# A change to a kernel

A Trainium2 kernel in raw Bass. Each change is traced through the code before it is run; then its result is given, and at the end why.

## The inputs

From the reference program:

~~~python
kernel_name = 'mk_xattn_ffn_d2_seqx_r8_4fec8c'
~~~

The reference program's inputs, by name, type and shape:

~~~text
x: float32 [4, 256, 256]
ctx_2048: float32 [4, 256, 256]
L0_ffn_gate_weight: float32 [64, 256]
L0_ffn_gate_up_proj: float32 [64, 192, 256]
L0_ffn_down_proj: float32 [64, 256, 96]
L1_ffn_w1: float32 [1024, 256]
L1_ffn_b1: float32 [1024]
L1_ffn_ln_g: float32 [1024]
L1_ffn_ln_b: float32 [1024]
L1_ffn_w2: float32 [256, 1024]
L1_ffn_b2: float32 [256]
~~~

## The kernel

This version passes the check below. Parts that the changes do not touch are left out, as marked.

~~~python
from contextlib import ExitStack
import concourse.bass as bass
from concourse import mybir
F32 = mybir.dt.float32
BF16 = mybir.dt.bfloat16
I32 = mybir.dt.int32
U32 = mybir.dt.uint32
ALU = mybir.AluOpType
ACT = mybir.ActivationFunctionType
AX = mybir.AxisListType
P = 128
BATCH, SEQ, D = 4, 256, 256
TOKENS = BATCH * SEQ
TILES = TOKENS // P
TPB = SEQ // P
KB = D // P
EXPERTS, INTER, TOPK = 64, 96, 4
HEADS = 16
HD = D // HEADS
INNER = 1024
IC = INNER // P
SLOTS = 96
MAIN = EXPERTS * SLOTS
SPILL_CHUNK = (TOKENS - SLOTS) // 8
SPILL = TOKENS - SLOTS
SPILL_CHUNKS = SPILL // SPILL_CHUNK
ALL_SLOTS = MAIN + EXPERTS * SPILL
EW = KB * 2 * INTER + D
KEY_TURN = 4
CTX_TURN = 2
CTX_FREE = 12
KEY_FREE = 24
AT = {'o0_copy': 6, 'o1_turn': 0, 'o1_add': 0, 'x3_stats': 1, 'x3_root': 1, 'x3_quant': 2, 'x3_turn': 3, 'x3_turned': 3, 'up': 4, 'inner': 4, 'acts': 5, 'h_stats': 6, 'h_root': 6, 'h_rstd': 7, 'h_norm': 7, 'h_sq': 10, 'h_largest': 10, 'h_quant': 11, 'h_turn': 0, 'h_turned': 0, 'down': 1, 'finish': 2, 'combine': 6, 'q_root': 6, 'q_norm': 8, 'q_rest1': 9, 'q_rest2': 10, 'q_part0': 8, 'q_part1': 9, 'q_part2': 10, 'q_turn': 11, 'q_copy_v': 11, 'q_copy_s': 11, 'o0_turn': 7, 'o0_add': 8, 'g_combine': 0, 'g_root': 0, 'g_norm': 1, 'g_part0': 1, 'g_turn': 4, 'g_copy': 3}
WEIGHT_TURN = 6
WEIGHT_FREE = 40
LATE_LOADS = 4
EARLY = 48
XBUF = 8
LEAD = 4
UNROLL = 8
FP8_MAX = 448.0
EXP_MASK = 0x7F800000
FP8_ROUND = 1.5 * 2.0 ** 20
FP8_LEAST = 2.0 ** -6
EXP_LN = "natural_log_exp_and_others"
SILU = "silu_and_others"
INT_ROUND = 1.5 * 2.0 ** 23
NEG = -30720.0
LN_EPS = 1e-5
PARTS = 6
SROWS = PARTS * HD
UNITS = [(0, [4 * u + i for i in range(4)]) for u in range(4)] + \
        [(1, [2 * u, 2 * u + 1]) for u in range(8)]
def build(nc, x_in, ctx_in, gate_in, wgu_in, wdn_in, w1_in, b1_in, g_in, lb_in, w2_in, b2_in, out):
    with ExitStack() as stack:
        def sb(name, shape, dt=F32):
            return stack.enter_context(nc.sbuf_tensor(name, shape, dt))
        sems = {}
        def sem(name):
            if name not in sems:
                sems[name] = stack.enter_context(nc.semaphore(name))
            return sems[name]
        xs = nc.dram_tensor("slot_rows", [ALL_SLOTS, D], F32, kind="Internal").ap()
        ys = nc.dram_tensor("expert_rows", [ALL_SLOTS, D], F32, kind="Internal").ap()
        bank = [stack.enter_context(nc.psum_tensor(f"bank{i}", [P, 512], F32)) for i in range(8)]
        arena = sb("arena", [P, EXPERTS * EW])
        def carve(start):
            at = [start]
            def take(n, dt=F32):
                floats = n if dt == F32 else n // 2
                a, at[0] = at[0], at[0] + floats
                assert at[0] <= EXPERTS * EW
                v = arena[:, a:a + floats]
                return v if dt == F32 else v.bitcast(dt)
            return take
        take = carve(EARLY * EW)
        ctx_a = take(TILES * D)
        cv = take(TILES * D)
        cm = take(TILES * D)
        xn = take(TPB * D)
        xv = take(TPB * D)
        xm = take(TPB * D)
        x1nT = take(TPB * KB * P)
        xq = take(TPB * D, BF16)
        xqT = take(KB * SEQ, BF16)
        wqT = take(KB * SEQ, BF16)
        wq = take(TILES * D, BF16)
        take = carve(0)
        ctx_c = take(TILES * D)
# ... lines 90 to 92 left out
        KT = [take(HEADS * SEQ, BF16) for _ in range(BATCH)]
# ... lines 94 to 100 left out
        QT = take(TPB * HEADS * P, BF16)
# ... lines 102 to 110 left out
        VE = take(TPB * D)
        VO = take(TPB * D)
# ... lines 113 to 192 left out
        GROUPS = [(0, 0, 1), (0, 1, 2)] + [(b, 0, TPB) for b in range(1, BATCH)]
        block = stack.enter_context(nc.Block())
        def bf(ap):
            return ap.bitcast(BF16)
# ... lines 197 to 207 left out
            def load_experts(lo, hi, name):
                dst = arena[:, lo * EW:hi * EW].rearrange("p (e w) -> p e w", w=EW)
                sp.dma_start(dst[:, :, 0:KB * 2 * INTER], wgu_in[:, lo:hi, :]).then_inc(sem(name), 16)
                sp.dma_start(dst[0:INTER, :, KB * 2 * INTER:EW], wdn_in[:, lo:hi, :]).then_inc(sem(name), 16)
# ... lines 212 to 413 left out
        def _(pe):
# ... lines 415 to 514 left out
            def turn_hidden(e, u, again):
                pe.wait_ge(sem("h_ready"), e + 1)
                if again:
                    pe.wait_ge(sem("hT_copied"), e - 1)
                pe.transpose(bank[4 + u % 2][0:INTER, 0:SLOTS], he[0:SLOTS, u % 2, :], ident_f[0:SLOTS, 0:SLOTS]) \
                    .then_inc(sem("hT_ready"), 1)
            def down(e, u, again):
                pe.wait_ge(sem("hT_copied"), e + 1)
                if again:
                    pe.wait_ge(sem("y_copied"), e - 1)
                pe.matmul(bank[6 + u % 2][0:SLOTS, 0:D], hTe[:, u % 2, :],
                          arena[0:INTER, bass.ds(e * EW + KB * 2 * INTER, D)], start=True, stop=True) \
                    .then_inc(sem("y_done"), 1)
            STEPS = (turn_rows, gate_up, turn_hidden, down)
# ... lines 529 to 589 left out
            U = len(UNITS)
            def turn_queries(b, g):
                if b == 0:
                    pe.wait_ge(sem("q_parts"), 3 * (g // 2 + 1))
                elif g == 0:
                    pe.wait_ge(sem("q_parts"), 3 * (b + 2))
                if g >= 2:
                    pe.wait_ge(sem(f"qT_copied{g % 2}"), 2 * b + 1)
                for h in range(8):
                    ins = pe.transpose(bf(bank[5 + g % 2][0:SROWS, :])[:, h * P:(h + 1) * P],
                                       Qv[:, g // 2, (g % 2) * 8 + h, :], ident_b[:])
                ins.then_inc(sem("qT_ready"), 1)
            def scores(b, u):
                qt, heads = UNITS[u]
                nk = (qt + 1) * P
                if u in (0, 4):
                    for i in range(2):
                        pe.wait_ge(sem(f"qT_copied{i}"), 2 * b + qt + 1)
                if b * U + u >= 2:
                    pe.wait_ge(sem("exp_done"), b * U + u - 1)
                for i, h in enumerate(heads):
                    o = bank[u % 2][:, i * nk:(i + 1) * nk]
                    pe.matmul(o, QT[0:SROWS, (qt * HEADS + h) * P:(qt * HEADS + h + 1) * P],
                              KT[b][0:SROWS, h * SEQ:h * SEQ + nk], start=True, stop=False)
                    ins = pe.matmul(o[:, qt * P:nk], ident_b[:], mask_b[:], start=False, stop=True)
                ins.then_inc(sem("scores_ready"), 1)
            def turn_probs(b, u):
                pe.wait_ge(sem("exp_done"), b * U + u + 1)
                if b * U + u >= 2:
                    pe.wait_ge(sem("pT_copied"), b * U + u - 1)
                for i in range(4):
                    ins = pe.transpose(bank[2 + u % 2][:, i * P:(i + 1) * P], Pb[u % 2][:, i * P:(i + 1) * P],
                                       ident_f[:])
                ins.then_inc(sem("pT_ready"), 1)
# ... lines 624 to 640 left out
                ins.then_inc(sem("pv_done"), 1)
            def turn_back(b, qt):
                pe.wait_ge(sem("oT_copied"), TPB * b + qt + 1)
                if qt == 1 and b < BATCH - 1:
                    pe.wait_ge(sem("qT_copied1"), 2 * (b + 2))
                if qt == 0 and b >= 1:
                    pe.wait_ge(sem("x3qT_copied"), b)
                for k in range(KB):
                    ins = pe.transpose(bank[7 - qt][:, k * P:(k + 1) * P], oTs[:, k * P:(k + 1) * P], ident_f[:])
                ins.then_inc(sem("o_ready"), 1)
            def turn_x3(c):
                pe.wait_ge(sem("x3q_ready"), c + 1)
                if c >= 1:
                    pe.wait_ge(sem("h2qT_copied"), TPB * c)
                for n in range(TPB * KB):
                    ins = pe.transpose(bf(bank[7][:, 0:256])[:, n * P:(n + 1) * P], x3q[:, n * P:(n + 1) * P],
                                       ident_b[:])
                ins.then_inc(sem("x3qT_ready"), 1)
            def up(c, j):
                t = c * TPB + j
                pe.wait_ge(sem("x3qT_copied"), c + 1)
                if j == 0 and c >= 1:
                    pe.wait_ge(sem("out_ready"), TPB * c)
                if j == 1:
                    pe.wait_ge(sem("z_done"), 2 * t)
                for n in range(2):
                    for k in range(KB):
                        ins = pe.matmul(bank[5 + n][:, :], x3qT[:, (j * KB + k) * P:(j * KB + k + 1) * P],
                                        w1q[:, k * INNER + n * 512:k * INNER + (n + 1) * 512],
                                        start=(k == 0), stop=(k == KB - 1))
                ins.then_inc(sem("up_ready"), 1)
            def turn_inner(c, j):
                t = c * TPB + j
                pe.wait_ge(sem("h2q_ready"), c + 1)
                if j == 0 and c + 1 < BATCH:
                    pe.wait_ge(sem("x3_ready"), TPB * (c + 1) + 1)
                if j == 1:
                    pe.wait_ge(sem("h2qT_copied"), t)
                for k in range(IC):
                    ins = pe.transpose(bf(bank[7][:, :])[:, k * P:(k + 1) * P],
                                       h2q[:, j * INNER + k * P:j * INNER + (k + 1) * P], ident_b[:])
                ins.then_inc(sem("h2qT_ready"), 1)
            def down(c):
                if c + 2 < BATCH:
                    pe.wait_ge(sem("qT_copied0"), 2 * (c + 3))
                for j in range(TPB):
                    pe.wait_ge(sem("h2qT_copied"), c * TPB + j + 1)
                    for k in range(IC):
                        ins = pe.matmul(bank[5][:, j * D:(j + 1) * D],
                                        h2qT[:, (j * IC + k) * P:(j * IC + k + 1) * P],
                                        w2q[:, k * D:(k + 1) * D], start=(k == 0), stop=(k == IC - 1))
                ins.then_inc(sem("down_ready"), 1)
            turn_queries(0, 0)
            turn_queries(0, 1)
            for i in range(BATCH + 2):
                att, ffn, nxt, end = i < BATCH, 1 <= i <= BATCH, i + 1 < BATCH, i >= 2
                for s in range(U + 2):
                    if att and s == AT["o0_turn"]:
                        turn_back(i, 0)
                    if i == 0 and s == AT["g_turn"]:
                        turn_queries(0, 2)
                        turn_queries(0, 3)
                    if att and s < U:
                        scores(i, s)
                    if nxt and 0 <= s - AT["q_turn"] < TPB:
                        turn_queries(i + 1, 2 * (s - AT["q_turn"]))
                        turn_queries(i + 1, 2 * (s - AT["q_turn"]) + 1)
                    if ffn and s == AT["o1_turn"]:
                        turn_back(i - 1, 1)
                    if end and 0 <= s - AT["h_turn"] < TPB:
                        turn_inner(i - 2, s - AT["h_turn"])
                    if att and 1 <= s <= U:
                        turn_probs(i, s - 1)
                    if att and s >= 2:
                        weigh_values(i, s - 2)
                    if end and s == AT["down"]:
                        down(i - 2)
                    if ffn and s == AT["x3_turn"]:
                        turn_x3(i - 1)
                    if ffn and 0 <= s - AT["up"] < TPB:
                        up(i - 1, s - AT["up"])
        @block.scalar
        def _(act):
            copy = act.copy
            act.wait_ge(sem("var1_ready"), 1)
            act.activation(rstd[:], rstd[:], ACT.Sqrt).then_inc(sem("std1_ready"), 1)
            act.wait_ge(sem("wrec_ready"), 1)
            cvb = cv.rearrange("p (b d) -> p b d", d=P)
            cxb = ctx_a.rearrange("p (b d) -> p b d", d=P)
            for i in range(BATCH + 1):
                if 1 <= i:
                    act.wait_ge(sem("var2_ready"), i)
                    act.activation(rstd[:, (i - 1) * TPB:i * TPB], rstd[:, (i - 1) * TPB:i * TPB], ACT.Sqrt) \
                        .then_inc(sem("std2_ready"), 1)
                for b in ((0, 1) if i == 0 else (i + 1,)):
                    if b < BATCH:
                        for n in range(b * TPB * KB, (b + 1) * TPB * KB):
                            ins = act.activation(cvb[:, n, :], cxb[:, n, :], ACT.Copy, scale=wrec[:, n:n + 1])
                        ins.then_inc(sem("ctx_scaled"), 1)
                if i < BATCH:
                    act.wait_ge(sem("wqT_ready"), i + 1)
                    if i >= 1:
                        act.wait_ge(sem("fp8_product"), TPB * i)
                    act.copy(wqT, bf(bank[1][:, 0:256])).then_inc(sem("wqT_copied"), 1)
                    act.wait_ge(sem("xqT_ready"), i + 1)
                    act.copy(xqT, bf(bank[2][:, 0:256])).then_inc(sem("xqT_copied"), 1)
                if 1 <= i:
                    act.wait_ge(sem("x1nT_ready"), i)
                    if i >= 2:
                        act.wait_ge(sem("logits_ready"), i - 1)
                    act.copy(x1nT, bank[5][:]).then_inc(sem("x1nT_copied"), 1)
            act.wait_ge(sem("nmax_ready"), 1)
            for t in range(TILES):
                if t >= 1:
                    act.wait_ge(sem("z_ready"), t)
                act.activation(ej[:], logits[:, t, :], ACT.Exp, bias=nmax[:, t:t + 1], scale=1.0,
                               accum_out=zsum[:, t:t + 1]).then_inc(sem("z_ready"), 1)
            act.activation(top4[:], top4[:], ACT.Exp).then_inc(sem("z_ready"), 1)
            def copy_rows(e, u, again):
                act.wait_ge(sem("xT_ready"), e + 1)
                if again:
                    act.wait_ge(sem("gu_ready"), e - 1)
                act.copy(xeT[:, u % 2, :], bank[u % 2][:, 0:KB * SLOTS]).then_inc(sem("xT_copied"), 1)
            def silu(e, u, again):
                act.wait_ge(sem("gu_ready"), e + 1)
                if again:
                    act.wait_ge(sem("h_ready"), e - 1)
                act.activation(sg[0:SLOTS, u % 2, :], bank[2 + u % 2][0:SLOTS, 0:INTER], ACT.Silu) \
                    .then_inc(sem("silu_ready"), 1)
            STEPS = (copy_rows, silu)
            for s in range(UNROLL):
                for lag, step in enumerate(STEPS):
                    if s >= lag:
                        step(s - lag, s - lag, s - lag >= 2)
            with act.Fori(1, EXPERTS // UNROLL) as turn:
                for u in range(UNROLL):
                    for lag, step in enumerate(STEPS):
# ... lines 778 to 786 left out
                    act.wait_ge(sem("spill_xT"), i + 1)
                    act.copy(spill_xT, bank[0][:, 0:KB * n]).then_inc(sem("spill_xT_copied"), 1)
                    act.wait_ge(sem("spill_gu"), i + 1)
                    act.activation(spill_sg, bank[2][0:n, 0:INTER], ACT.Silu).then_inc(sem("spill_silu"), 1)
            U = len(UNITS)
            Qv = Q6.rearrange("p (r c d) -> p r c d", c=PARTS, d=HD)
            rooted = [0]
            def root(out, var, scale, bias):
                act.activation(out, var, ACT.Ln, scale=scale, bias=bias).then_inc(sem("act_chain"), 1)
                rooted[0] += 1
                act.wait_ge(sem("act_chain"), rooted[0])
                return act.activation(out, out, ACT.Exp, scale=-0.5)
            def exps(b, u):
                qt, heads = UNITS[u]
                nk = (qt + 1) * P
                act.wait_ge(sem("snm_ready"), b * U + u + 1)
                if b * U + u >= 2:
                    act.wait_ge(sem("pT_ready"), b * U + u - 1)
                for i, h in enumerate(heads):
                    c = qt * HEADS + h
                    ins = act.activation(Pb[u % 2][:, i * nk:(i + 1) * nk], bank[u % 2][:, i * nk:(i + 1) * nk],
                                         ACT.Exp, bias=snm[:, c:c + 1], scale=1.0,
                                         accum_out=ssum[:, c:c + 1])
                ins.then_inc(sem("exp_done"), 1)
            def query_root(g):
                b, lo, hi = GROUPS[g]
                act.wait_ge(sem("q_var"), g + 1)
                root(qv[:, 1, lo:hi], qmv[:, lo:hi, 1], float(HD), eps[:, 1:2]).then_inc(sem("q_rooted"), 1)
            def query_parts(g, n):
                b, lo, hi = GROUPS[g]
                x2v = x2n.rearrange("p (r d) -> p r d", d=HD)
                qrv = qr.rearrange("p (r d) -> p r d", d=HD)
                act.wait_ge(sem("q_rest"), 3 * g + n + 1)
                if n == 0 and b >= 1:
                    act.wait_ge(sem("qT_ready"), 4 * b)
                first, last = ((0, 3), (3, 5), (5, 6))[n]
                rows = slice(lo * HEADS, hi * HEADS)
                src = (x2v if n == 0 else qrv)[:, rows, :].unsqueeze(2) \
                    .to_broadcast([P, (hi - lo) * HEADS, last - first, HD])
                act.copy(Qv[:, rows, first:last, :], src).then_inc(sem("q_parts"), 1)
            def copy_queries(b, g):
                act.wait_ge(sem("qT_ready"), 4 * b + g + 1)
                if g == 0 and b >= 1:
                    act.wait_ge(sem("scores_ready"), U * b)
                o = ((g // 2) * HEADS + (g % 2) * 8) * P
                act.copy(QT[0:SROWS, o:o + 8 * P], bf(bank[5 + g % 2][0:SROWS, :])) \
                    .then_inc(sem(f"qT_copied{g % 2}"), 1)
            act.preload_act_table_set(EXP_LN)
            act.wait_ge(sem("eps_made"), 2)
            query_root(0)
            for n in range(3):
                query_parts(0, n)
            copy_queries(0, 0)
            for i in range(BATCH + 2):
                att, ffn, nxt, end = i < BATCH, 1 <= i <= BATCH, i + 1 < BATCH, i >= 2
                c = i - 1
                for s in range(U + 2):
                    if att and s < U:
                        exps(i, s)
                    if i == 0 and s == AT["g_root"]:
                        query_root(1)
                    for n in range(3):
                        if i == 0 and s == AT["g_part0"] + n:
                            query_parts(1, n)
                    if i == 0 and s == AT["g_copy"]:
                        copy_queries(0, 2)
                    if end and 0 <= s - AT["h_turned"] < TPB:
                        j = s - AT["h_turned"]
                        act.wait_ge(sem("h2qT_ready"), (c - 1) * TPB + j + 1)
                        if c >= 2:
                            act.wait_ge(sem("down_ready"), c - 1)
                        act.copy(h2qT[:, j * INNER:(j + 1) * INNER], bf(bank[7][:, :])) \
                            .then_inc(sem("h2qT_copied"), 1)
                    if ffn and s == AT["x3_root"]:
                        act.wait_ge(sem("x3_var"), c + 1)
                        root(xv2[:, 1, :], xv2[:, 0, :], 1.0, 0.0).then_inc(sem("x3_rooted"), 1)
                    if ffn and s == AT["x3_turned"]:
                        act.wait_ge(sem("x3qT_ready"), c + 1)
                        act.copy(x3qT, bf(bank[7][:, 0:256])).then_inc(sem("x3qT_copied"), 1)
                    if ffn and s == AT["acts"]:
                        act.preload_act_table_set(SILU)
                        for j in range(TPB):
                            act.wait_ge(sem("z_done"), 2 * (c * TPB + j + 1))
                            act.activation(hb[:, j, :], hb[:, j, :], ACT.Silu).then_inc(sem("silu_done"), 1)
                        for j in range(TPB):
                            act.wait_ge(sem("silu_done"), c * TPB + j + 1)
                            act.activation(hb[:, j, :], hb[:, j, :], ACT.Gelu).then_inc(sem("gelu_done"), 1)
                        act.preload_act_table_set(EXP_LN)
                    if nxt and s == AT["q_root"]:
                        query_root(i + 2)
                    if ffn and s == AT["h_root"]:
                        act.wait_ge(sem("h_var"), c + 1)
                        root(hv[:, 1, :], hmv[:, :, 1], 1.0, eps[:, 0:1]).then_inc(sem("h_rooted"), 1)
                    if ffn and s == AT["h_norm"]:
                        act.wait_ge(sem("h_rstd"), c + 1)
                        act.activation(hb[:, 1, :], hb[:, 1, :], ACT.Identity, scale=hv[:, 1, 1:2],
                                       bias=nbias[:, 0:1]).then_inc(sem("hn_ready"), 1)
                    if nxt and s == AT["q_part0"]:
                        query_parts(i + 2, 0)
                    if nxt and s == AT["q_part1"]:
                        query_parts(i + 2, 1)
                    if ffn and s == AT["h_sq"]:
                        for j in range(TPB):
                            act.wait_ge(sem(f"affine{j}_done"), c + 1)
                            act.activation(sqj, hb[:, j, :], ACT.Square, accum_out=hsq[:, j:j + 1]) \
                                .then_inc(sem("h_sq"), 1)
                            act.wait_ge(sem("h_sq"), c * TPB + j + 1)
                        root(hv[:, 4, :], hsq[:], 1.0 / INNER, eps[:, 0:1]).then_inc(sem("h_rms"), 1)
                    if nxt and s == AT["q_part2"]:
                        query_parts(i + 2, 2)
                    if nxt and 0 <= s - AT["q_copy_s"] < TPB:
                        copy_queries(i + 1, 2 * (s - AT["q_copy_s"]))
        @block.vector
        def _(dve):
            seq = [0]
            def then(ins):
                seq[0] += 1
                ins.then_inc(sem("dve_chain"), 1)
                dve.wait_ge(sem("dve_chain"), seq[0])
            def later(ins):
                seq[0] += 1
                ins.then_inc(sem("dve_chain"), 1)
            dve.wait_ge(sem("x_loaded"), 16)
            for t in range(TILES):
                ins = dve.bn_stats(stats[:, t, :], x[:, t, :])
            then(ins)
            for t in range(TILES):
                ins = dve.bn_aggr(mv[:, t, :], stats[:, t, :])
            then(ins)
            dve.tensor_scalar(rstd[:], mv[:, :, 1], LN_EPS, None, ALU.add).then_inc(sem("var1_ready"), 1)
            dve.wait_ge(sem("ctx_loaded"), 16)
            cx = ctx_a.rearrange("p (b d) -> p b d", d=P)
            dve.tensor_reduce(cmax[:], cx, AX.X, ALU.max, apply_absolute_value=True).then_inc(sem("cmax_ready"), 1)
            dve.wait_ge(sem("std1_ready"), 1)
            then(dve.reciprocal(rstd[:], rstd[:]))
            dve.wait_ge(sem("cmax_turned"), 1)
            then(dve.tensor_reduce(cmax1[:], bank[0][0:TILES * KB, 0:P], AX.X, ALU.max))
            dve.tensor_copy(cmaxb[:], cmax1[:].to_broadcast([TILES * KB, P])).then_inc(sem("cmaxb_ready"), 1)
            dve.wait_ge(sem("cmax_spread"), 1)
            then(dve.tensor_scalar(wsafe[:], bank[0][:, P:P + TILES * KB], 1e-6, None, ALU.max))
            then(dve.reciprocal(wrec[:], wsafe[:]))
            dve.tensor_scalar(wrec[:], wrec[:], FP8_MAX, None, ALU.mult).then_inc(sem("wrec_ready"), 1)
            then(dve.tensor_scalar(wsafe[:], wsafe[:], 1.0 / FP8_MAX, None, ALU.mult))
            def steps(v, m):
                then(dve.tensor_scalar(m.bitcast(I32), v.bitcast(I32), EXP_MASK, None, ALU.bitwise_and))
                return dve.tensor_scalar(m, m, FP8_LEAST, FP8_ROUND, ALU.max, ALU.mult)
            def ctx_steps(b):
                o = b * TPB * D
                dve.wait_ge(sem("ctx_scaled"), b + 1)
                steps(cv[:, o:o + TPB * D], cm[:, o:o + TPB * D]).then_inc(sem("ctx_steps"), 1)
            xnb = xn.rearrange("p (b d) -> p b d", d=P)
            def quantize(b):
                for j in range(TPB):
                    t = b * TPB + j
                    ins = dve.tensor_scalar(xn[:, j * D:(j + 1) * D], x[:, t, :], mv[:, t, 0:1], rstd[:, t:t + 1],
                                            ALU.subtract, ALU.mult)
                then(ins)
                then(dve.tensor_reduce(xsafe[:], xnb, AX.X, ALU.max, apply_absolute_value=True))
                then(dve.tensor_scalar(xsafe[:], xsafe[:], 1e-4, None, ALU.max))
                then(dve.reciprocal(xrec[:], xsafe[:]))
                then(dve.tensor_scalar(xrec[:], xrec[:], FP8_MAX, None, ALU.mult))
                then(dve.tensor_tensor(xv.rearrange("p (b d) -> p b d", d=P), xnb,
                                       xrec[:].unsqueeze(2).to_broadcast([P, TPB * KB, P]), ALU.mult))
                then(steps(xv, xm))
                then(dve.tensor_tensor(xv, xv, xm, ALU.add))
                if b >= 1:
                    dve.wait_ge(sem("xqT_ready"), b)
                dve.tensor_tensor(xq, xv, xm, ALU.subtract).then_inc(sem("xq_ready"), 1)
# ... lines 955 to 1073 left out
            def copy_y(e, u, again):
                dve.wait_ge(sem("y_done"), e + 1)
                if not isinstance(e, int):
                    dve.wait_ge(sem(f"y_stored{u % 4}"), (e - u % 4) * 4)
                elif e >= 4:
                    dve.wait_ge(sem(f"y_stored{u % 4}"), 16 * (e // 4))
                dve.tensor_copy(ye[0:SLOTS, u % 4, :], bank[6 + u % 2][0:SLOTS, 0:D]).then_inc(sem("y_copied"), 1)
            STEPS = (None, hidden, copy_hidden, copy_y)
# ... lines 1082 to 1151 left out
            U = len(UNITS)
# ... lines 1153 to 1155 left out
            def refine(est, var, tmp):
                then(dve.scalar_tensor_tensor(out=tmp, in0=est, scalar=-0.5, in1=est, op0=ALU.mult, op1=ALU.mult))
                then(dve.tensor_tensor(tmp, tmp, var, ALU.mult))
                return dve.scalar_tensor_tensor(out=est, in0=tmp, scalar=1.5, in1=est, op0=ALU.add, op1=ALU.mult)
            def combine(g):
                b, lo, hi = GROUPS[g]
                for j in range(lo, hi):
                    dve.wait_ge(sem(f"y_here{j}"), b + 1)
                    dve.wait_ge(sem(f"y_gathered{j}"), 16 * TOPK * (b + 1))
                for k in range(TOPK):
                    for j in range(lo, hi):
                        t, n = b * TPB + j, j * TOPK + k
                        ins = dve.scalar_tensor_tensor(out=x[:, t, :], in0=yg[:, n * D:(n + 1) * D],
                                                       scalar=comb[:, t, k:k + 1], in1=x[:, t, :],
                                                       op0=ALU.mult, op1=ALU.add)
                        if k == TOPK - 1:
                            ins.then_inc(sem("combined"), 1)
                        elif j == hi - 1:
                            then(ins)
                dve.wait_ge(sem("combined"), TPB * b + hi)
                stat_rows(b, qmv, "q_var", g + 1, lo, hi)
# ... lines 1177 to 1187 left out
            def norm_queries(g):
                b, lo, hi = GROUPS[g]
                later(dve.tensor_scalar(qv[:, 0, lo:hi], qmv[:, lo:hi, 1], LN_EPS, float(HD), ALU.add, ALU.mult))
                dve.wait_ge(sem("q_rooted"), g + 1)
                then(refine(qv[:, 1, lo:hi], qv[:, 0, lo:hi], qv[:, 2, lo:hi]))
                if b >= 1:
                    dve.wait_ge(sem("q_parts"), 3 * g)
                for j in range(lo, hi):
                    ins = dve.tensor_scalar(x2n[:, j * D:(j + 1) * D], x[:, b * TPB + j, :], qmv[:, j, 0:1],
                                            qv[:, 1, j:j + 1], ALU.subtract, ALU.mult)
                ins.then_inc(sem("q_rest"), 1)
                dve.wait_ge(sem("q_rest"), 3 * g + 1)
            def rest(g, n):
                b, lo, hi = GROUPS[g]
                rows = slice(lo * HEADS, hi * HEADS)
                dve.wait_ge(sem("q_parts"), 3 * g + n)
                dve.tensor_tensor(qrv[:, rows, :], (x2v if n == 1 else qrv)[:, rows, :],
                                  Qv[:, rows, 0 if n == 1 else 3, :], ALU.subtract).then_inc(sem("q_rest"), 1)
                dve.wait_ge(sem("q_rest"), 3 * g + n + 1)
            def copy_queries(b, g):
                dve.wait_ge(sem("qT_ready"), 4 * b + g + 1)
                o = ((g // 2) * HEADS + (g % 2) * 8) * P
                dve.tensor_copy(QT[0:SROWS, o:o + 8 * P], bf(bank[5 + g % 2][0:SROWS, :])) \
                    .then_inc(sem(f"qT_copied{g % 2}"), 1)
            def largest(b, u):
                qt, heads = UNITS[u]
                c, nh = qt * HEADS + heads[0], len(heads)
                dve.wait_ge(sem("scores_ready"), b * U + u + 1)
                dve.tensor_reduce(snm[:, c:c + nh], bank[u % 2][:].rearrange("p (h k) -> p h k", h=nh),
                                  AX.X, ALU.max, negate=True).then_inc(sem("snm_ready"), 1)
            def copy_probs(b, u):
                dve.wait_ge(sem("pT_ready"), b * U + u + 1)
                if b * U + u >= 2:
                    dve.wait_ge(sem("pv_done"), b * U + u - 1)
                dve.tensor_copy(PTb[u % 2], bank[2 + u % 2][:]).then_inc(sem("pT_copied"), 1)
            def copy_out(b, qt):
                dve.wait_ge(sem("pv_done"), b * U + (4 if qt == 0 else U))
                if TPB * b + qt >= 1:
                    dve.wait_ge(sem("o_ready"), TPB * b + qt)
                dve.tensor_copy(oTs, bank[4][:, 0:D]).then_inc(sem("oT_copied"), 1)
            def add_attention(b, qt):
                t = b * TPB + qt
                dve.wait_ge(sem("exp_done"), b * U + (4 if qt == 0 else U))
                then(dve.reciprocal(sinv[:], ssum[:, qt * HEADS:(qt + 1) * HEADS]))
                dve.wait_ge(sem("o_ready"), t + 1)
                then(dve.tensor_tensor(on.rearrange("p (h d) -> p h d", d=HD),
                                       bank[7 - qt][:, 0:D].rearrange("p (h d) -> p h d", d=HD),
                                       sinv[:].unsqueeze(2).to_broadcast([P, HEADS, HD]), ALU.mult))
                dve.tensor_tensor(x[:, t, :], x[:, t, :], on, ALU.add).then_inc(sem("x3_ready"), 1)
                dve.wait_ge(sem("x3_ready"), t + 1)
            def steps_of(sc, big, rms):
# ... lines 1239 to 1241 left out
                then(dve.tensor_tensor(sc[:, 3, :], sc[:, 3, :], rms, ALU.mult))
            def x3_stats(c):
                stat_rows(c, xmv, None)
                then(dve.tensor_scalar(xv2[:, 0, 0:TPB], xmv[:, :, 1], LN_EPS, None, ALU.add))
                then(dve.reciprocal(xv2[:, 3, 0:TPB], xv2[:, 0, 0:TPB]))
                then(dve.tensor_tensor(xv2[:, 3, 0:TPB], xv2[:, 3, 0:TPB], xmv[:, :, 1], ALU.mult))
                dve.tensor_scalar(xv2[:, 0, TPB:2 * TPB], xv2[:, 3, 0:TPB], LN_EPS, None, ALU.add) \
                    .then_inc(sem("x3_var"), 1)
                dve.wait_ge(sem("x3_var"), c + 1)
            def x3_quant(c):
                dve.wait_ge(sem("x3_rooted"), c + 1)
                then(refine(xv2[:, 1, :], xv2[:, 0, :], xv2[:, 2, :]))
                for j in range(TPB):
                    ins = dve.tensor_scalar(x3n[:, j * D:(j + 1) * D], x[:, c * TPB + j, :], xmv[:, j, 0:1],
                                            xv2[:, 1, j:j + 1], ALU.subtract, ALU.mult)
                then(ins)
                then(dve.tensor_reduce(xsc[:, 0, :], x3n.rearrange("p (j d) -> p j d", j=TPB), AX.X, ALU.max,
                                       apply_absolute_value=True))
                steps_of(xsc, xsc[:, 0, :], xv2[:, 1, TPB:2 * TPB])
                for j in range(TPB):
                    ins = dve.tensor_scalar(x3n[:, j * D:(j + 1) * D], x3n[:, j * D:(j + 1) * D],
                                            xsc[:, 3, j:j + 1], INT_ROUND, ALU.mult, ALU.add)
                then(ins)
                dve.tensor_scalar(x3q, x3n, INT_ROUND, 127.0, ALU.subtract, ALU.min).then_inc(sem("x3q_ready"), 1)
                later(dve.tensor_scalar(xsc[:, 4, :], xsc[:, 2, :], winv[:, 0:1], None, ALU.mult))
            def inner(c, j):
                t = c * TPB + j
                dve.wait_ge(sem("up_ready"), t + 1)
                dve.wait_ge(sem("dve_chain"), seq[0])
                for n in range(2):
                    dve.scalar_tensor_tensor(out=hb[:, j, n * 512:(n + 1) * 512], in0=bank[5 + n][:, :],
                                             scalar=xsc[:, 4, j:j + 1], in1=b1b[:, n * 512:(n + 1) * 512],
                                             op0=ALU.mult, op1=ALU.add).then_inc(sem("z_done"), 1)
            def inner_stats(c):
                for j in range(TPB):
                    dve.wait_ge(sem("gelu_done"), c * TPB + j + 1)
                    for n in range(2):
                        ins = dve.bn_stats(st2[:, 2 * j + n, :], hb[:, j, n * 512:(n + 1) * 512])
                then(ins)
                dve.bn_aggr(hmv[:, 0, :], st2[:, 0:2, :])
                dve.bn_aggr(hmv[:, 1, :], st2[:, 2:4, :]).then_inc(sem("h_var"), 1)
                dve.wait_ge(sem("h_var"), c + 1)
                later(dve.tensor_scalar(hv[:, 0, :], hmv[:, :, 1], LN_EPS, None, ALU.add))
            def inner_rstd(c):
                dve.wait_ge(sem("h_rooted"), c + 1)
                then(refine(hv[:, 1, :], hv[:, 0, :], hv[:, 2, :]))
                dve.scalar_tensor_tensor(out=nbias[:], in0=hmv[:, 1, 0:1], scalar=-1.0, in1=hv[:, 1, 1:2],
                                         op0=ALU.mult, op1=ALU.mult).then_inc(sem("h_rstd"), 1)
                then(dve.scalar_tensor_tensor(out=hb[:, 0, :], in0=hb[:, 0, :], scalar=hmv[:, 0, 0:1], in1=lgb,
                                              op0=ALU.subtract, op1=ALU.mult))
                dve.scalar_tensor_tensor(out=hb[:, 0, :], in0=hb[:, 0, :], scalar=hv[:, 1, 0:1], in1=lbb,
                                         op0=ALU.mult, op1=ALU.add).then_inc(sem("affine0_done"), 1)
                dve.wait_ge(sem("affine0_done"), c + 1)
            def inner_largest(c):
                dve.wait_ge(sem("affine1_done"), c + 1)
                then(dve.tensor_reduce(hsc[:, 0, :], hb, AX.X, ALU.max, apply_absolute_value=True))
            def inner_quant(c):
                dve.wait_ge(sem("h_rms"), c + 1)
                then(dve.tensor_scalar(hv[:, 3, :], hsq[:], 1.0 / INNER, LN_EPS, ALU.mult, ALU.add))
                then(refine(hv[:, 4, :], hv[:, 3, :], hv[:, 5, :]))
                steps_of(hsc, hsc[:, 0, :], hv[:, 4, :])
                for j in range(TPB):
                    ins = dve.tensor_scalar(hb[:, j, :], hb[:, j, :], hsc[:, 3, j:j + 1], INT_ROUND,
                                            ALU.mult, ALU.add)
                then(ins)
                if c >= 1:
                    dve.wait_ge(sem("h2qT_ready"), TPB * c)
                dve.tensor_scalar(h2q, hb.rearrange("p j n -> p (j n)"), INT_ROUND, 127.0, ALU.subtract, ALU.min) \
                    .then_inc(sem("h2q_ready"), 1)
                later(dve.tensor_scalar(hsc[:, 4, :], hsc[:, 2, :], winv[:, 1:2], None, ALU.mult))
            def finish(c):
                dve.wait_ge(sem("x3_biased"), c + 1)
                dve.wait_ge(sem("down_ready"), c + 1)
                dve.wait_ge(sem("dve_chain"), seq[0])
                for j in range(TPB):
                    t = c * TPB + j
                    dve.scalar_tensor_tensor(out=x[:, t, :], in0=bank[5][:, j * D:(j + 1) * D],
                                             scalar=hsc[:, 4, j:j + 1], in1=x[:, t, :],
                                             op0=ALU.mult, op1=ALU.add).then_inc(sem("out_ready"), 1)
            combine(0)
            norm_queries(0)
            rest(0, 1)
            rest(0, 2)
            copy_queries(0, 1)
            dve.wait_ge(sem("ffn_loaded"), 16 * 4)
            for i in range(BATCH + 2):
                att, ffn, nxt, end = i < BATCH, 1 <= i <= BATCH, i + 1 < BATCH, i >= 2
                for s in range(U + 2):
                    if att and s < U:
                        largest(i, s)
                    if i == 0 and s == AT["g_combine"]:
                        combine(1)
                    if i == 0 and s == AT["g_norm"]:
                        norm_queries(1)
                    for n in (1, 2):
                        if i == 0 and s == AT["g_part0"] + n:
                            rest(1, n)
                    if i == 0 and s == AT["g_copy"]:
                        copy_queries(0, 3)
                    if att and s == AT["o0_copy"]:
                        copy_out(i, 0)
                    if att and 1 <= s <= U:
                        copy_probs(i, s - 1)
                    if ffn and s == AT["o1_add"]:
                        add_attention(i - 1, 1)
                    if ffn and s == AT["x3_stats"]:
                        x3_stats(i - 1)
                    if end and s == AT["finish"]:
                        finish(i - 2)
                    if ffn and s == AT["x3_quant"]:
                        x3_quant(i - 1)
                    if ffn and 0 <= s - AT["inner"] < TPB:
                        inner(i - 1, s - AT["inner"])
                    if nxt and s == AT["combine"]:
                        combine(i + 2)
                    if ffn and s == AT["h_stats"]:
                        inner_stats(i - 1)
                    if att and s == AT["o0_add"]:
                        add_attention(i, 0)
                    if ffn and s == AT["h_rstd"]:
                        inner_rstd(i - 1)
                    if nxt and s == AT["q_norm"]:
                        norm_queries(i + 2)
                    if nxt and s == AT["q_rest1"]:
                        rest(i + 2, 1)
                    if nxt and s == AT["q_rest2"]:
                        rest(i + 2, 2)
                    if ffn and s == AT["h_largest"]:
                        inner_largest(i - 1)
                    if nxt and 0 <= s - AT["q_copy_v"] < TPB:
                        copy_queries(i + 1, 2 * (s - AT["q_copy_v"]) + 1)
                    if ffn and s == AT["h_quant"]:
                        inner_quant(i - 1)
                if att:
                    copy_out(i, 1)
_INS = ["x", "ctx_2048", "L0_ffn_gate_weight", "L0_ffn_gate_up_proj", "L0_ffn_down_proj",
        "L1_ffn_w1", "L1_ffn_b1", "L1_ffn_ln_g", "L1_ffn_ln_b", "L1_ffn_w2", "L1_ffn_b2"]
def kernel(**inputs):
    import numpy as _np
    import concourse.bacc as _bacc
    from concourse.bass_utils import run_bass_kernel_spmd as _run
    a = {n: _np.asarray(inputs[n]) for n in _INS}
    a["L0_ffn_gate_weight"] = a["L0_ffn_gate_weight"].reshape(EXPERTS, KB, P).transpose(2, 1, 0)
    a["L0_ffn_gate_up_proj"] = a["L0_ffn_gate_up_proj"].reshape(EXPERTS, 2 * INTER, KB, P) \
        .transpose(3, 0, 2, 1).reshape(P, EXPERTS, KB * 2 * INTER)
    a["L0_ffn_down_proj"] = a["L0_ffn_down_proj"].transpose(2, 0, 1)
    a["L1_ffn_w1"] = a["L1_ffn_w1"].reshape(INNER, KB, P).transpose(2, 1, 0)
    a["L1_ffn_w2"] = a["L1_ffn_w2"].reshape(D, IC, P).transpose(2, 1, 0)
    nc = _bacc.Bacc("TRN2", target_bir_lowering=False, num_devices=1)
    arrays, args = {}, []
    for name in _INS:
        arrays[f"in_{name}"] = _np.ascontiguousarray(a[name])
        args.append(nc.dram_tensor(f"in_{name}", arrays[f"in_{name}"].shape, F32, kind="ExternalInput").ap())
    out = nc.dram_tensor("out_0", (BATCH, SEQ, D), F32, kind="ExternalOutput").ap()
    build(nc, *args, out)
    r = _run(nc, [arrays], core_ids=[0])
    return r.results[0]["out_0"]
~~~

## The check

Each version is built for the chip and then run in the instruction-level simulator with its race detector on. The run must end, and the outputs must be finite and agree with the reference within bounds. A version can fail by a data race, a semaphore race, a deadlock, NaN or inf, wrong values, a read of memory that it has not written, or a refusal by the build. The simulator fills memory that was never written with NaN and refuses most reads of bytes that still belong to an earlier tile.

## Change 1, to the kernel above

~~~diff
--- before.py
+++ after.py
@@ -30,7 +30,7 @@
 CTX_TURN = 2
 CTX_FREE = 12
 KEY_FREE = 24
-AT = {'o0_copy': 6, 'o1_turn': 0, 'o1_add': 0, 'x3_stats': 1, 'x3_root': 1, 'x3_quant': 2, 'x3_turn': 3, 'x3_turned': 3, 'up': 4, 'inner': 4, 'acts': 5, 'h_stats': 6, 'h_root': 6, 'h_rstd': 7, 'h_norm': 7, 'h_sq': 10, 'h_largest': 10, 'h_quant': 11, 'h_turn': 0, 'h_turned': 0, 'down': 1, 'finish': 2, 'combine': 6, 'q_root': 6, 'q_norm': 8, 'q_rest1': 9, 'q_rest2': 10, 'q_part0': 8, 'q_part1': 9, 'q_part2': 10, 'q_turn': 11, 'q_copy_v': 11, 'q_copy_s': 11, 'o0_turn': 7, 'o0_add': 8, 'g_combine': 0, 'g_root': 0, 'g_norm': 1, 'g_part0': 1, 'g_turn': 4, 'g_copy': 3}
+AT = {'o0_copy': 13, 'o1_turn': 1, 'o1_add': 1, 'x3_stats': 3, 'x3_root': 3, 'x3_quant': 5, 'x3_turn': 7, 'x3_turned': 7, 'up': 9, 'inner': 9, 'acts': 11, 'h_stats': 13, 'h_root': 13, 'h_rstd': 15, 'h_norm': 15, 'h_sq': 21, 'h_largest': 21, 'h_quant': 23, 'h_turn': 1, 'h_turned': 1, 'down': 3, 'finish': 5, 'combine': 13, 'q_root': 13, 'q_norm': 17, 'q_rest1': 19, 'q_rest2': 21, 'q_part0': 17, 'q_part1': 19, 'q_part2': 21, 'q_turn': 23, 'q_copy_v': 23, 'q_copy_s': 23, 'o0_turn': 13, 'o0_add': 17, 'g_combine': 1, 'g_root': 1, 'g_norm': 3, 'g_part0': 3, 'g_turn': 9, 'g_copy': 7}
 WEIGHT_TURN = 6
 WEIGHT_FREE = 40
 LATE_LOADS = 4
@@ -694,31 +694,32 @@
             turn_queries(0, 1)
             for i in range(BATCH + 2):
                 att, ffn, nxt, end = i < BATCH, 1 <= i <= BATCH, i + 1 < BATCH, i >= 2
-                for s in range(U + 2):
-                    if att and s == AT["o0_turn"]:
+                for h in range(2 * (U + 2)):
+                    s, early = h // 2, h % 2 == 0
+                    if att and h == AT["o0_turn"]:
                         turn_back(i, 0)
-                    if i == 0 and s == AT["g_turn"]:
+                    if i == 0 and h == AT["g_turn"]:
                         turn_queries(0, 2)
                         turn_queries(0, 3)
-                    if att and s < U:
+                    if att and early and s < U:
                         scores(i, s)
-                    if nxt and 0 <= s - AT["q_turn"] < TPB:
-                        turn_queries(i + 1, 2 * (s - AT["q_turn"]))
-                        turn_queries(i + 1, 2 * (s - AT["q_turn"]) + 1)
-                    if ffn and s == AT["o1_turn"]:
+                    if nxt and h - AT["q_turn"] in (0, 2):
+                        turn_queries(i + 1, 2 * ((h - AT["q_turn"]) // 2))
+                        turn_queries(i + 1, 2 * ((h - AT["q_turn"]) // 2) + 1)
+                    if ffn and h == AT["o1_turn"]:
                         turn_back(i - 1, 1)
-                    if end and 0 <= s - AT["h_turn"] < TPB:
-                        turn_inner(i - 2, s - AT["h_turn"])
-                    if att and 1 <= s <= U:
+                    if end and h - AT["h_turn"] in (0, 2):
+                        turn_inner(i - 2, (h - AT["h_turn"]) // 2)
+                    if att and not early and 1 <= s <= U:
                         turn_probs(i, s - 1)
-                    if att and s >= 2:
+                    if att and not early and s >= 2:
                         weigh_values(i, s - 2)
-                    if end and s == AT["down"]:
+                    if end and h == AT["down"]:
                         down(i - 2)
-                    if ffn and s == AT["x3_turn"]:
+                    if ffn and h == AT["x3_turn"]:
                         turn_x3(i - 1)
-                    if ffn and 0 <= s - AT["up"] < TPB:
-                        up(i - 1, s - AT["up"])
+                    if ffn and h - AT["up"] in (0, 2):
+                        up(i - 1, (h - AT["up"]) // 2)
         @block.scalar
         def _(act):
             copy = act.copy
@@ -840,30 +841,31 @@
             for i in range(BATCH + 2):
                 att, ffn, nxt, end = i < BATCH, 1 <= i <= BATCH, i + 1 < BATCH, i >= 2
                 c = i - 1
-                for s in range(U + 2):
-                    if att and s < U:
+                for h in range(2 * (U + 2)):
+                    s, early = h // 2, h % 2 == 0
+                    if att and early and s < U:
                         exps(i, s)
-                    if i == 0 and s == AT["g_root"]:
+                    if i == 0 and h == AT["g_root"]:
                         query_root(1)
                     for n in range(3):
-                        if i == 0 and s == AT["g_part0"] + n:
+                        if i == 0 and h == AT["g_part0"] + n:
                             query_parts(1, n)
-                    if i == 0 and s == AT["g_copy"]:
+                    if i == 0 and h == AT["g_copy"]:
                         copy_queries(0, 2)
-                    if end and 0 <= s - AT["h_turned"] < TPB:
-                        j = s - AT["h_turned"]
+                    if end and h - AT["h_turned"] in (0, 2):
+                        j = (h - AT["h_turned"]) // 2
                         act.wait_ge(sem("h2qT_ready"), (c - 1) * TPB + j + 1)
                         if c >= 2:
                             act.wait_ge(sem("down_ready"), c - 1)
                         act.copy(h2qT[:, j * INNER:(j + 1) * INNER], bf(bank[7][:, :])) \
                             .then_inc(sem("h2qT_copied"), 1)
-                    if ffn and s == AT["x3_root"]:
+                    if ffn and h == AT["x3_root"]:
                         act.wait_ge(sem("x3_var"), c + 1)
                         root(xv2[:, 1, :], xv2[:, 0, :], 1.0, 0.0).then_inc(sem("x3_rooted"), 1)
-                    if ffn and s == AT["x3_turned"]:
+                    if ffn and h == AT["x3_turned"]:
                         act.wait_ge(sem("x3qT_ready"), c + 1)
                         act.copy(x3qT, bf(bank[7][:, 0:256])).then_inc(sem("x3qT_copied"), 1)
-                    if ffn and s == AT["acts"]:
+                    if ffn and h == AT["acts"]:
                         act.preload_act_table_set(SILU)
                         for j in range(TPB):
                             act.wait_ge(sem("z_done"), 2 * (c * TPB + j + 1))
@@ -872,30 +874,30 @@
                             act.wait_ge(sem("silu_done"), c * TPB + j + 1)
                             act.activation(hb[:, j, :], hb[:, j, :], ACT.Gelu).then_inc(sem("gelu_done"), 1)
                         act.preload_act_table_set(EXP_LN)
-                    if nxt and s == AT["q_root"]:
+                    if nxt and h == AT["q_root"]:
                         query_root(i + 2)
-                    if ffn and s == AT["h_root"]:
+                    if ffn and h == AT["h_root"]:
                         act.wait_ge(sem("h_var"), c + 1)
                         root(hv[:, 1, :], hmv[:, :, 1], 1.0, eps[:, 0:1]).then_inc(sem("h_rooted"), 1)
-                    if ffn and s == AT["h_norm"]:
+                    if ffn and h == AT["h_norm"]:
                         act.wait_ge(sem("h_rstd"), c + 1)
                         act.activation(hb[:, 1, :], hb[:, 1, :], ACT.Identity, scale=hv[:, 1, 1:2],
                                        bias=nbias[:, 0:1]).then_inc(sem("hn_ready"), 1)
-                    if nxt and s == AT["q_part0"]:
+                    if nxt and h == AT["q_part0"]:
                         query_parts(i + 2, 0)
-                    if nxt and s == AT["q_part1"]:
+                    if nxt and h == AT["q_part1"]:
                         query_parts(i + 2, 1)
-                    if ffn and s == AT["h_sq"]:
+                    if ffn and h == AT["h_sq"]:
                         for j in range(TPB):
                             act.wait_ge(sem(f"affine{j}_done"), c + 1)
                             act.activation(sqj, hb[:, j, :], ACT.Square, accum_out=hsq[:, j:j + 1]) \
                                 .then_inc(sem("h_sq"), 1)
                             act.wait_ge(sem("h_sq"), c * TPB + j + 1)
                         root(hv[:, 4, :], hsq[:], 1.0 / INNER, eps[:, 0:1]).then_inc(sem("h_rms"), 1)
-                    if nxt and s == AT["q_part2"]:
+                    if nxt and h == AT["q_part2"]:
                         query_parts(i + 2, 2)
-                    if nxt and 0 <= s - AT["q_copy_s"] < TPB:
-                        copy_queries(i + 1, 2 * (s - AT["q_copy_s"]))
+                    if nxt and h - AT["q_copy_s"] in (0, 2):
+                        copy_queries(i + 1, 2 * ((h - AT["q_copy_s"]) // 2))
         @block.vector
         def _(dve):
             seq = [0]
@@ -1326,51 +1328,52 @@
             dve.wait_ge(sem("ffn_loaded"), 16 * 4)
             for i in range(BATCH + 2):
                 att, ffn, nxt, end = i < BATCH, 1 <= i <= BATCH, i + 1 < BATCH, i >= 2
-                for s in range(U + 2):
-                    if att and s < U:
+                for h in range(2 * (U + 2)):
+                    s, early = h // 2, h % 2 == 0
+                    if att and early and s < U:
                         largest(i, s)
-                    if i == 0 and s == AT["g_combine"]:
+                    if i == 0 and h == AT["g_combine"]:
                         combine(1)
-                    if i == 0 and s == AT["g_norm"]:
+                    if i == 0 and h == AT["g_norm"]:
                         norm_queries(1)
                     for n in (1, 2):
-                        if i == 0 and s == AT["g_part0"] + n:
+                        if i == 0 and h == AT["g_part0"] + n:
                             rest(1, n)
-                    if i == 0 and s == AT["g_copy"]:
+                    if i == 0 and h == AT["g_copy"]:
                         copy_queries(0, 3)
-                    if att and s == AT["o0_copy"]:
+                    if att and h == AT["o0_copy"]:
                         copy_out(i, 0)
-                    if att and 1 <= s <= U:
+                    if att and not early and 1 <= s <= U:
                         copy_probs(i, s - 1)
-                    if ffn and s == AT["o1_add"]:
+                    if ffn and h == AT["o1_add"]:
                         add_attention(i - 1, 1)
-                    if ffn and s == AT["x3_stats"]:
+                    if ffn and h == AT["x3_stats"]:
                         x3_stats(i - 1)
-                    if end and s == AT["finish"]:
+                    if end and h == AT["finish"]:
                         finish(i - 2)
-                    if ffn and s == AT["x3_quant"]:
+                    if ffn and h == AT["x3_quant"]:
                         x3_quant(i - 1)
-                    if ffn and 0 <= s - AT["inner"] < TPB:
-                        inner(i - 1, s - AT["inner"])
-                    if nxt and s == AT["combine"]:
+                    if ffn and h - AT["inner"] in (0, 2):
+                        inner(i - 1, (h - AT["inner"]) // 2)
+                    if nxt and h == AT["combine"]:
                         combine(i + 2)
-                    if ffn and s == AT["h_stats"]:
+                    if ffn and h == AT["h_stats"]:
                         inner_stats(i - 1)
-                    if att and s == AT["o0_add"]:
+                    if att and h == AT["o0_add"]:
                         add_attention(i, 0)
-                    if ffn and s == AT["h_rstd"]:
+                    if ffn and h == AT["h_rstd"]:
                         inner_rstd(i - 1)
-                    if nxt and s == AT["q_norm"]:
+                    if nxt and h == AT["q_norm"]:
                         norm_queries(i + 2)
-                    if nxt and s == AT["q_rest1"]:
+                    if nxt and h == AT["q_rest1"]:
                         rest(i + 2, 1)
-                    if nxt and s == AT["q_rest2"]:
+                    if nxt and h == AT["q_rest2"]:
                         rest(i + 2, 2)
-                    if ffn and s == AT["h_largest"]:
+                    if ffn and h == AT["h_largest"]:
                         inner_largest(i - 1)
-                    if nxt and 0 <= s - AT["q_copy_v"] < TPB:
-                        copy_queries(i + 1, 2 * (s - AT["q_copy_v"]) + 1)
-                    if ffn and s == AT["h_quant"]:
+                    if nxt and h - AT["q_copy_v"] in (0, 2):
+                        copy_queries(i + 1, 2 * ((h - AT["q_copy_v"]) // 2) + 1)
+                    if ffn and h == AT["h_quant"]:
                         inner_quant(i - 1)
                 if att:
                     copy_out(i, 1)
~~~

### Trace

1. The diff, in order:
 - `AT`: all slots renumbered to half-steps. Most old s become 2s+1. `o0_turn` 7 becomes 13, `g_turn` 4 becomes 9, `g_copy` 3 becomes 7, and `g_part0` 1 becomes 3.
 - Tensor loop: `for h in range(2 * (U + 2))`, with `s, early = h // 2, h % 2 == 0`. `scores` runs on even h; `turn_probs` and `weigh_values` run on odd h. Touched: banks 0-7, `qT_ready`, `scores_ready`, `pT_ready`, `pv_done`, `o_ready`, `x3qT_ready`, `up_ready`, `h2qT_ready`, `down_ready`.
 - Scalar loop: the same split, with `exps` on even h and the rest by `AT`. Touched: `exp_done`, `q_rooted`, `q_parts`, `qT_copied0`, and the FFN semaphores.
 - Vector loop: `largest` on even h and `copy_probs` on odd h, the rest by `AT`. Touched, among others: `snm_ready`, `pT_copied`, `oT_copied`, `q_rest`, `qT_copied1`, `x3_ready`.
 No shape, buffer, operand or wait value inside the called functions changes.

2. Loop ranges. `U = len(UNITS)` is 4 + 8 = 12, so h runs 0..27 and s runs 0..13, each s met twice. `scores` runs at h = 0, 2, ..., 22 for u = 0..11. `turn_probs(i, s - 1)` runs at odd h with s = 1..12, which is h = 3..25. `weigh_values` with s = 2..13 runs at h = 5..27. Each unit is issued once, as before. Two-trip items such as `h - AT["up"] in (0, 2)` give h = 9 and 11, and `// 2` gives 0 and 1. The largest slot is 23 + 2 = 25, inside 27, so nothing is dropped.

3. `g_part0`: the scalar and vector loops use `h == AT["g_part0"] + n` without doubling n, so the parts land at h = 3, 4, 5 instead of 3, 5, 7. Does this break the exchange for group 1? Vector: `norm_queries(1)` at h=3 raises `q_rest` to 4, `rest(1, 1)` at h=4 waits `q_parts` >= 4, and `rest(1, 2)` at h=5 waits >= 5. Scalar: `query_parts(1, 0)` at h=3 waits `q_rest` >= 4, part 1 at h=4 waits >= 5, part 2 at h=5 waits >= 6. Each wait is met by the other engine's item of the same h or earlier. `exps(0, 2)` at h=4 needs `snm_ready` 3, from `largest(0, 2)` at vector h=4, which precedes `rest(1, 1)`. The chain ends with `q_parts` = 6.

4. Relative order on the tensor queue, old against new, item by item:
 - `o1_turn` old s=0 after `scores(0)`; new h=1, after h=0. Same.
 - `h_turn` old s=0, 1 between `scores` and `turn_probs`; new h=1, 3. Same.
 - `down`, `x3_turn`, `up`: the end of s=1, 3, and 4, 5; new h=3, 7, 9, 11. Same.
 - `q_turn`: old s=11, 12; new h=23, 25, after `scores(11)` at h=22 and before `turn_probs(10)` at h=23. Same.
 - `o0_turn`: old before `scores(7)`; new h=13, before `turn_probs(5)` and `weigh_values(4)`. Moved earlier.
 - `g_turn`: old at s=4 *before* `scores(0, 4)`; new h=9, while `scores(0, 4)` is at h=8. Moved later, past that call.

5. `o0_turn` at h=13: can it wait for something behind it? `turn_back(i, 0)` waits `oT_copied` >= 2i + 1. Vector `copy_out(i, 0)` at h=13 stands before `copy_probs(i, 5)` and waits `pv_done` >= 12i + 4, that is `weigh_values` of units 0..3. Unit 3 is at s=5, h=11 on the tensor queue, ahead of h=13. `copy_out` also waits `o_ready` >= 2i, reached by `turn_back(i - 1, 1)` at h=1. The other wait, `x3qT_copied` >= i, comes from the h=7 transposition. This place closes with no cycle. The inside of `weigh_values` is partly left out and is not needed for that conclusion.

6. `g_turn` past `scores(0, 4)`: does unit 4 need what `g_turn` makes? `UNITS[4]` is `(1, [0, 1])`, so qt = 1. The function reads:
 `if u in (0, 4):` / `pe.wait_ge(sem(f"qT_copied{i}"), 2 * b + qt + 1)` for i = 0 and 1.
 With b = 0 and qt = 1 both waits ask for 2.

7. Who raises `qT_copied0` to 2? Scalar `copy_queries(b, g)` with g even gives one increment each. `copy_queries(0, 0)` before the loop gives 1. The second is `copy_queries(0, 2)` at `g_copy`, h=7. It begins with `act.wait_ge(sem("qT_ready"), 4 * b + g + 1)`, that is `qT_ready` >= 3. Likewise `qT_copied1`: vector `copy_queries(0, 1)` gives 1 before the loop, and `copy_queries(0, 3)` at h=7 gives the second, waiting `qT_ready` >= 4.

8. Who raises `qT_ready`? Only `turn_queries`, by `ins.then_inc(sem("qT_ready"), 1)`. Before the loop, `turn_queries(0, 0)` and `(0, 1)` bring it to 2. The next are `turn_queries(0, 2)` and `(0, 3)` under `if i == 0 and h == AT["g_turn"]`, at h=9 on the tensor queue. The calls for i + 1 stand at h=23.

9. Walk of i = 0. Tensor: h=0 `scores(0, 0)` waits both `qT_copied` >= 1, met by the pre-loop copies. h=2, 4, 6: `scores` 1, 2, 3; unit 3 needs `exp_done` >= 2. h=3, 5, 7: `turn_probs` 0, 1, 2; unit 2 needs `exp_done` >= 3 and `pT_copied` >= 1. `weigh_values` 0 and 1 run at h=5 and 7, and the probabilities they consume were copied at vector h=3 and 5.
 h=8: `scores(0, 4)` waits `qT_copied0` >= 2 while the value is 1.
 Scalar: after `exps(0, 3)` at h=6 it stops at h=7 in `copy_queries(0, 2)`, with `qT_ready` = 2 and 3 wanted.
 Vector: after `largest(0, 3)` at h=6 it stops at h=7 in `copy_queries(0, 3)`, with 4 wanted. This comes before its `copy_probs(0, 2)`.
 Tensor cannot pass h=8 to reach h=9. The three engines stand in a ring.

10. Could the tensor queue bring the h=9 transposes ahead of the blocked wait? The Trainium skill's TensorE page states that only LDWEIGHTS is pulled ahead and that matmuls stay in program order; a transpose is a matmul in transpose mode. A wait issued earlier in the queue also holds what stands behind it. In the old order `g_turn` preceded `scores(i, s)` within s=4, so this ring did not exist.

11. The scalar and vector `g_copy` at h=7 taken alone: waiting there for a tensor item at h=9 would be harmless if tensor could get there, as the old s=3 copy waited for the old s=4 turn. The cycle comes only from the wait in `scores(0, 4)`.

12. Earlier failure? Before h=8 of i = 0 the tensor order is unchanged, and the scalar and vector items keep their waits. `combine(1)` and `query_root(1)` sit at h=1, behind `largest(0, 0)` and `exps(0, 0)` as before. `scores`, `exps` and `largest` on banks 0 and 1 are still guarded by `exp_done` and `scores_ready`. No new operand appears, so nothing printed gives the build a rule to refuse.

13. Weighing: the ring of step 9 is certain on every schedule and is met in the first attention batch, before any reordered bank use such as `o0_turn` at h=13. The forecast is a hang with tensor at `qT_copied0` >= 2 in `scores(0, 4)`, and scalar and vector at `qT_ready` >= 3 and >= 4.

Verdict before the run: it deadlocks (chance of passing: 2 in 100).

### Result

The version deadlocked.

~~~text
DeadlockException: Deadlock detected!
simulate(): machine quiescent with 9 timeline(s) still parked — deadlock:
  Core 0: PE waits for ACT, ACT waits for PE.
  The program has branches, so an instruction said to be still to come may never run.
  Core 0: PE is stuck at I-2643 (EventSemaphore, just before kernel.py:612): qT_copied0 (Sem201) is 1 and must be >= 2. ACT I-4084 (TensorCopy, kernel.py:833) would add 1, but ACT is stuck at it; 6 more instructions would add to it.
  Core 0: ACT is stuck at I-4084 (TensorCopy, kernel.py:833): qT_ready (Sem200) is 2 and must be >= 3. PE I-2657 (Matmult, kernel.py:599) would add 1, but comes 13 instructions after I-2643, where PE is stuck; 13 more instructions would add to it.
  Core 0: PL is stuck at I-993 (TensorCopy, kernel.py:389): pv_done (Sem159) is 2 and must be >= 12. PE I-2678 (Matmult, kernel.py:637) would add 1, but comes 31 instructions after I-2643, where PE is stuck; 45 more instructions would add to it.
  Core 0: SP is stuck at I-529 (DMACopy, kernel.py:284): out_ready (Sem138) is 0 and must be >= 1. DVE I-5892 (TensorScalarPtr, kernel.py:1320) would add 1, but comes 222 instructions after I-5530, where DVE is stuck; 7 more instructions would add to it.
  Core 0: DVE is stuck at I-5530 (TensorCopy, kernel.py:1212): qT_ready (Sem200) is 2 and must be >= 4. PE I-2657 (Matmult, kernel.py:59
~~~

## Trying a fix

Steps 6 to 9 found this fault: PE's qT_copied0 of 1 against 2 is the wait in scores(0, 4), and ACT's qT_ready of 2 against 3 is the wait in copy_queries(0, 2). DVE's 4, its line cut short, is copy_queries(0, 3). Slot 9 of g_turn set it off; slot 8 runs it before that scores call.

~~~diff
--- before.py
+++ after.py
@@ -31,5 +31,5 @@
 CTX_FREE = 12
 KEY_FREE = 24
-AT = {'o0_copy': 13, 'o1_turn': 1, 'o1_add': 1, 'x3_stats': 3, 'x3_root': 3, 'x3_quant': 5, 'x3_turn': 7, 'x3_turned': 7, 'up': 9, 'inner': 9, 'acts': 11, 'h_stats': 13, 'h_root': 13, 'h_rstd': 15, 'h_norm': 15, 'h_sq': 21, 'h_largest': 21, 'h_quant': 23, 'h_turn': 1, 'h_turned': 1, 'down': 3, 'finish': 5, 'combine': 13, 'q_root': 13, 'q_norm': 17, 'q_rest1': 19, 'q_rest2': 21, 'q_part0': 17, 'q_part1': 19, 'q_part2': 21, 'q_turn': 23, 'q_copy_v': 23, 'q_copy_s': 23, 'o0_turn': 13, 'o0_add': 17, 'g_combine': 1, 'g_root': 1, 'g_norm': 3, 'g_part0': 3, 'g_turn': 9, 'g_copy': 7}
+AT = {'o0_copy': 13, 'o1_turn': 1, 'o1_add': 1, 'x3_stats': 3, 'x3_root': 3, 'x3_quant': 5, 'x3_turn': 7, 'x3_turned': 7, 'up': 9, 'inner': 9, 'acts': 11, 'h_stats': 13, 'h_root': 13, 'h_rstd': 15, 'h_norm': 15, 'h_sq': 21, 'h_largest': 21, 'h_quant': 23, 'h_turn': 1, 'h_turned': 1, 'down': 3, 'finish': 5, 'combine': 13, 'q_root': 13, 'q_norm': 17, 'q_rest1': 19, 'q_rest2': 21, 'q_part0': 17, 'q_part1': 19, 'q_part2': 21, 'q_turn': 23, 'q_copy_v': 23, 'q_copy_s': 23, 'o0_turn': 13, 'o0_add': 17, 'g_combine': 1, 'g_root': 1, 'g_norm': 3, 'g_part0': 3, 'g_turn': 8, 'g_copy': 7}
 WEIGHT_TURN = 6
 WEIGHT_FREE = 40
~~~

At h=8 the g_turn branch stands before scores(0, 4), so qT_ready reaches 4 and both h=7 copies can finish before that call waits. The turn needs q_parts at 6, which the scalar queue raises by h=5. Slot 8 adds no wait and no buffer. The remaining risk is o0_turn at h=13, now ahead of weigh_values(4), whose body is partly left out; its printed waits close, so a pass is likely. Chance of passing: 92 in 100.

The patched version passed the check.

The pass confirms that `g_turn` at 8 breaks the ring, and in the simulator it also clears `o0_turn` at 13 and the undoubled `g_part0 + n`; the patched version was not run on a chip. The patch cures the fault by restoring the old place within s=4, with no wait added. It gives up only the late half-step for that one item; the split loops stay.

## Why change 1 failed

The rule that decides the case: on one in-order queue, work that a wait depends on through other engines must be issued before that wait. It comes from the pair of waits in `scores` and the two `copy_queries` functions. Before the change, only the position of the `g_turn` branch above `scores` in the body of s=4 protected them.

A chip would likely hang too: the waits are in the kernel, and the Trainium skill's hang page lists an unsatisfiable set of semaphore waits as a cause.

The trace in hindsight. The forecast of the trace was right. Steps 6 to 9 decided it, and steps 6 and 7 hold. Step 8 puts the calls for `i + 1` at h=23; two of the four stand at h=25, which is also after h=9 and changes nothing. Step 9 counts three engines in the ring, while the message reports it between PE and ACT. DVE waits on PE, and PE would need DVE only at its next wait, the one for `qT_copied1`. Step 5 noted that `weigh_values` is partly left out and did not rest on its body. The pass of the patched version, which keeps `o0_turn` at 13 and `g_part0` at 3, settles the questions of steps 3 and 5 in the simulator.

To carry over. When items of a schedule are moved on an in-order queue, check for each moved item whether it still comes before the same-queue call whose wait it indirectly feeds: here `g_turn` had run ahead of `scores` inside one step and slipped behind it.
